# Retimed stage schedule and rebalanced SBUF/PSUM slots in the pair-pipelined MetaFormer kernel

A Trainium2 kernel in Tile, reviewed for correctness before it was run.

## The reference

~~~python
import numpy as np
import jax
import jax.numpy as jnp
def _softmax(x, axis=-1):
    return jax.nn.softmax(x, axis=axis)
def _gelu(x):
    return jax.nn.gelu(x, approximate=True)
def _silu(x):
    return jax.nn.silu(x)
def _sigmoid(x):
    return jax.nn.sigmoid(x)
def _layernorm(x, axis=-1, eps=1e-5):
    m = jnp.mean(x, axis=axis, keepdims=True)
    v = jnp.var(x, axis=axis, keepdims=True)
    return (x - m) / jnp.sqrt(v + eps)
def _scatter_add(tgt, idx, src, axis=0):
    return tgt.at[idx].add(src)
def _segment_sum(src, seg, n):
    return jax.ops.segment_sum(src, seg, n)
kernel_name = 'mk_metaformer_d2_conv_nhwc128_f57141'
def setup_inputs(seed: int = 0):
    np.random.seed(seed)
    _w = jnp.asarray
    def _rec_inputs():
        import jax
        import jax.numpy as jnp
        _gk = jax.random.key(seed)
        x = -0.0003957 + 1 * jax.random.normal(jax.random.fold_in(_gk, 1), (32, 56, 56, 128), jnp.float32)
        return x
    x = _rec_inputs()
    def _L0_conv_setup():
        import jax, jax.numpy as jnp
        import numpy as np
        from jax import lax
        EPS = 0.001
        def _sign_pm1(v):
            return jnp.where(v >= 0, jnp.ones_like(v), -jnp.ones_like(v))
        key = jax.random.key(seed)
        k1, k2 = jax.random.split(key)
        B, H, Wd, Cin, Cout, KS = (32, 56, 56, 128, 128, 3)
        x = jax.random.normal(k1, (B, H, Wd, Cin), dtype=jnp.float32)
        gamma = jnp.ones((Cin,), dtype=jnp.float32)
        beta = jnp.zeros((Cin,), dtype=jnp.float32)
        W = jax.random.normal(k2, (KS, KS, Cin, Cout), dtype=jnp.float32) * 0.1
        return {'x': x, 'gamma': gamma, 'beta': beta, 'W': W}
    _L0_conv_all = _L0_conv_setup()
    _L0_conv_in = {k: v for k, v in _L0_conv_all.items() if k in ('gamma', 'beta', 'W', )}
    del _L0_conv_all
    def _L0_ffn_setup():
        import jax, jax.numpy as jnp
        import numpy as np
        B, N, D, C, E, K = (8, 8192, 128, 128, 8, 2)
        key = jax.random.key(seed)
        k0, k1, k2 = jax.random.split(key, 3)
        x = jax.random.normal(k0, (B, N, D), dtype=jnp.float32)
        router_w = jax.random.normal(k1, (D, E), dtype=jnp.float32) * 0.05
        router_b = jnp.zeros((E,), dtype=jnp.float32)
        expert_w = jax.random.normal(k2, (E, D, C), dtype=jnp.float32) * (1.0 / np.sqrt(D))
        expert_b = jnp.zeros((E, C), dtype=jnp.float32)
        return {'x': x, 'router_w': router_w, 'router_b': router_b, 'expert_w': expert_w, 'expert_b': expert_b}
    _L0_ffn_all = _L0_ffn_setup()
    _L0_ffn_in = {k: v for k, v in _L0_ffn_all.items() if k in ('router_w', 'router_b', 'expert_w', 'expert_b', )}
    del _L0_ffn_all
    def _L1_conv_setup():
        import jax, jax.numpy as jnp
        import numpy as np
        EPS = 1e-05
        def _ln(x, g, b):
            m = jnp.mean(x, axis=-1, keepdims=True)
            v = jnp.var(x, axis=-1, keepdims=True)
            return (x - m) / jnp.sqrt(v + EPS) * g + b
        key = jax.random.key(seed)
        ks = jax.random.split(key, 16)
        B, N, CZ, C = (1, 512, 128, 16)
        s_cz = 1.0 / np.sqrt(CZ)
        s_c = 1.0 / np.sqrt(C)
        def lin(k, fan_in, shape):
            return jax.random.uniform(k, shape, jnp.float32, -1.0, 1.0) / np.sqrt(fan_in)
        return {'x': jax.random.normal(ks[0], (B, N, N, CZ), jnp.float32), 'Wa1': lin(ks[1], CZ, (CZ, C)), 'ba1': lin(ks[2], CZ, (C,)), 'Wa2': lin(ks[3], CZ, (CZ, C)), 'ba2': lin(ks[4], CZ, (C,)), 'Wb1': lin(ks[5], CZ, (CZ, C)), 'bb1': lin(ks[6], CZ, (C,)), 'Wb2': lin(ks[7], CZ, (CZ, C)), 'bb2': lin(ks[8], CZ, (C,)), 'ln2_g': jnp.ones((C,), jnp.float32), 'ln2_b': jnp.zeros((C,), jnp.float32), 'Wg': lin(ks[9], CZ, (CZ, CZ)), 'bg': lin(ks[10], CZ, (CZ,)), 'Wz': lin(ks[11], C, (C, CZ)), 'bz': lin(ks[12], C, (CZ,))}
    _L1_conv_all = _L1_conv_setup()
    _L1_conv_in = {k: v for k, v in _L1_conv_all.items() if k in ('Wa1', 'ba1', 'Wa2', 'ba2', 'Wb1', 'bb1', 'Wb2', 'bb2', 'ln2_g', 'ln2_b', 'Wg', 'bg', 'Wz', 'bz', )}
    del _L1_conv_all
    def _L1_ffn_setup():
        import jax, jax.numpy as jnp
        import numpy as np
        B, S, D, E, H, O, K = (512, 2048, 128, 64, 512, 128, 8)
        key = jax.random.key(seed)
        k0, k1, k2, k3 = jax.random.split(key, 4)
        x = jax.random.normal(k0, (B, S, D), dtype=jnp.float32)
        gate_w = jax.random.normal(k1, (E, D), dtype=jnp.float32) * (1.0 / np.sqrt(D))
        gate_b = jnp.zeros((E,), dtype=jnp.float32)
        weight1 = jax.random.uniform(k2, (E, D + 1, H), dtype=jnp.float32, minval=-1.0, maxval=1.0) * (1.0 / np.sqrt(D + 1))
        weight2 = jax.random.uniform(k3, (E, H + 1, O), dtype=jnp.float32, minval=-1.0, maxval=1.0) * (1.0 / np.sqrt(H + 1))
        return {'x': x, 'gate_w': gate_w, 'gate_b': gate_b, 'weight1': weight1, 'weight2': weight2}
    _L1_ffn_all = _L1_ffn_setup()
    _L1_ffn_in = {k: v for k, v in _L1_ffn_all.items() if k in ('gate_w', 'gate_b', 'weight1', 'weight2', )}
    del _L1_ffn_all
    return {
        "x": x,
        "L0_conv_gamma": _L0_conv_in["gamma"],
        "L0_conv_beta": _L0_conv_in["beta"],
        "L0_conv_W": _L0_conv_in["W"],
        "L0_ffn_router_w": _L0_ffn_in["router_w"],
        "L0_ffn_router_b": _L0_ffn_in["router_b"],
        "L0_ffn_expert_w": _L0_ffn_in["expert_w"],
        "L0_ffn_expert_b": _L0_ffn_in["expert_b"],
        "L1_conv_Wa1": _L1_conv_in["Wa1"],
        "L1_conv_ba1": _L1_conv_in["ba1"],
        "L1_conv_Wa2": _L1_conv_in["Wa2"],
        "L1_conv_ba2": _L1_conv_in["ba2"],
        "L1_conv_Wb1": _L1_conv_in["Wb1"],
        "L1_conv_bb1": _L1_conv_in["bb1"],
        "L1_conv_Wb2": _L1_conv_in["Wb2"],
        "L1_conv_bb2": _L1_conv_in["bb2"],
        "L1_conv_ln2_g": _L1_conv_in["ln2_g"],
        "L1_conv_ln2_b": _L1_conv_in["ln2_b"],
        "L1_conv_Wg": _L1_conv_in["Wg"],
        "L1_conv_bg": _L1_conv_in["bg"],
        "L1_conv_Wz": _L1_conv_in["Wz"],
        "L1_conv_bz": _L1_conv_in["bz"],
        "L1_ffn_gate_w": _L1_ffn_in["gate_w"],
        "L1_ffn_gate_b": _L1_ffn_in["gate_b"],
        "L1_ffn_weight1": _L1_ffn_in["weight1"],
        "L1_ffn_weight2": _L1_ffn_in["weight2"],
    }
def reference(x, L0_conv_gamma, L0_conv_beta, L0_conv_W, L0_ffn_router_w, L0_ffn_router_b, L0_ffn_expert_w, L0_ffn_expert_b, L1_conv_Wa1, L1_conv_ba1, L1_conv_Wa2, L1_conv_ba2, L1_conv_Wb1, L1_conv_bb1, L1_conv_Wb2, L1_conv_bb2, L1_conv_ln2_g, L1_conv_ln2_b, L1_conv_Wg, L1_conv_bg, L1_conv_Wz, L1_conv_bz, L1_ffn_gate_w, L1_ffn_gate_b, L1_ffn_weight1, L1_ffn_weight2):
    import jax
    import jax.numpy as jnp
    def _L0_conv_ref(x, gamma, beta, W):
        import jax, jax.numpy as jnp
        import numpy as np
        from jax import lax
        EPS = 0.001
        def _sign_pm1(v):
            return jnp.where(v >= 0, jnp.ones_like(v), -jnp.ones_like(v))
        axes = (0, 1, 2)
        mean = jnp.mean(x, axis=axes, keepdims=True)
        var = jnp.var(x, axis=axes, keepdims=True)
        x_hat = (x - mean) * lax.rsqrt(var + EPS)
        out_bn = gamma * x_hat + beta
        x_bin = _sign_pm1(out_bn)
        scale = jnp.mean(jnp.abs(W), axis=(0, 1, 2))
        W_bin = _sign_pm1(W) * scale
        x_pad = jnp.pad(x_bin, ((0, 0), (1, 1), (1, 1), (0, 0)), constant_values=1.0)
        out = lax.conv_general_dilated(x_pad, W_bin, window_strides=(1, 1), padding='VALID', dimension_numbers=('NHWC', 'HWIO', 'NHWC'))
        return out
    def _L0_ffn_ref(x, router_w, router_b, expert_w, expert_b):
        import jax, jax.numpy as jnp
        import numpy as np
        B, N, D, C, E, K = (8, 8192, 128, 128, 8, 2)
        router_probs = jax.nn.softmax(x @ router_w + router_b, axis=-1)
        top_p, top_i = jax.lax.top_k(router_probs, K)
        top_p = top_p / jnp.sum(top_p, axis=-1, keepdims=True)
        expert_out = jnp.einsum('bnd,edc->bnec', x, expert_w) + expert_b
        gathered = jnp.take_along_axis(expert_out, top_i[..., None], axis=2)
        return jnp.einsum('bnk,bnkc->bnc', top_p, gathered)
    def _L1_conv_ref(x, Wa1, ba1, Wa2, ba2, Wb1, bb1, Wb2, bb2, ln2_g, ln2_b, Wg, bg, Wz, bz):
        import jax, jax.numpy as jnp
        import numpy as np
        EPS = 1e-05
        def _ln(x, g, b):
            m = jnp.mean(x, axis=-1, keepdims=True)
            v = jnp.var(x, axis=-1, keepdims=True)
            return (x - m) / jnp.sqrt(v + EPS) * g + b
        direction = 'outgoing'
        a = jax.nn.sigmoid((x @ Wa1 + ba1) * (x @ Wa2 + ba2))
        b = jax.nn.sigmoid((x @ Wb1 + bb1) * (x @ Wb2 + bb2))
        if direction == 'incoming':
            a = jnp.swapaxes(a, 1, 2)
            b = jnp.swapaxes(b, 1, 2)
        g = jax.nn.sigmoid(x @ Wg + bg)
        z = jnp.einsum('bikc,bkjc->bijc', a, b)
        return g * (_ln(z, ln2_g, ln2_b) @ Wz + bz)
    def _L1_ffn_ref(x, gate_w, gate_b, weight1, weight2):
        import jax, jax.numpy as jnp
        import numpy as np
        B, S, D, E, H, O, K = (512, 2048, 128, 64, 512, 128, 8)
        Bn, Sn, Dn = x.shape
        logits = jnp.einsum('bsd,ed->bse', x, gate_w) + gate_b
        probs = jax.nn.softmax(logits, axis=1)
        vals, idx = jax.lax.top_k(probs.transpose(0, 2, 1), K)
        topv = vals.transpose(0, 2, 1)
        topi = idx.transpose(0, 2, 1)
        flat_idx = topi.reshape(Bn, K * E)
        gathered = jnp.take_along_axis(x, flat_idx[:, :, None], axis=1)
        gathered = gathered.reshape(Bn, K, E, Dn)
        pooled = jnp.einsum('bked,bke->bed', gathered, topv)
        ones = jnp.ones((E, Bn, 1), dtype=x.dtype)
        h = jnp.concatenate([pooled.transpose(1, 0, 2), ones], axis=-1)
        h = jax.nn.gelu(jnp.einsum('ebd,edh->ebh', h, weight1), approximate=False)
        h = jnp.concatenate([h, ones], axis=-1)
        out = jnp.einsum('ebh,eho->ebo', h, weight2)
        out = out.transpose(1, 0, 2)
        weighted = jnp.einsum('beo,bke->bkeo', out, topv).reshape(Bn, K * E, O)
        outputs = jnp.zeros((Bn, Sn, O), dtype=x.dtype)
        outputs = outputs.at[jnp.arange(Bn)[:, None], flat_idx].add(weighted)
        return outputs
    def _gn(v, G=32, eps=1e-5):
        B_, H_, W_, C_ = v.shape
        g = v.reshape(B_, H_, W_, G, C_ // G)
        m = jnp.mean(g, axis=(1, 2, 4), keepdims=True)
        s = jnp.var(g, axis=(1, 2, 4), keepdims=True)
        return ((g - m) / jnp.sqrt(s + eps)).reshape(v.shape)
    def _ln_c(v, eps=1e-6):
        m = jnp.mean(v, axis=-1, keepdims=True)
        s = jnp.var(v, axis=-1, keepdims=True)
        return (v - m) / jnp.sqrt(s + eps)
    def _ln_t(v, eps=1e-5):
        m = jnp.mean(v, axis=-1, keepdims=True)
        s = jnp.var(v, axis=-1, keepdims=True)
        return (v - m) / jnp.sqrt(s + eps)
    def _to_tokens(v):
        B_, H_, W_, C_ = v.shape
        return v.reshape(B_, H_ * W_, C_)
    def _from_tokens(t, like):
        return t.reshape(like.shape)
    x = x + _L0_conv_ref(_ln_c(x), L0_conv_gamma, L0_conv_beta, L0_conv_W)
    t = _to_tokens(x)
    t = t + _L0_ffn_ref(_ln_t(t), L0_ffn_router_w, L0_ffn_router_b, L0_ffn_expert_w, L0_ffn_expert_b)
    x = _from_tokens(t, x)
    x = x + _L1_conv_ref(_ln_c(x), L1_conv_Wa1, L1_conv_ba1, L1_conv_Wa2, L1_conv_ba2, L1_conv_Wb1, L1_conv_bb1, L1_conv_Wb2, L1_conv_bb2, L1_conv_ln2_g, L1_conv_ln2_b, L1_conv_Wg, L1_conv_bg, L1_conv_Wz, L1_conv_bz)
    t = _to_tokens(x)
    t = t + _L1_ffn_ref(_ln_t(t), L1_ffn_gate_w, L1_ffn_gate_b, L1_ffn_weight1, L1_ffn_weight2)
    x = _from_tokens(t, x)
    return x
~~~

## The kernel before

This version deadlocked:

~~~text
DeadlockException: Deadlock detected!
Tile x_126_5668 (needed by I-5669, InstDMACopy from kernel.py::198) is waiting for a slot of tag 'x' of pool 'xp' (bufs=14); all of that tag's slots are held by x_112_3849, x_113_3851, x_114_3853, x_115_3872, x_116_3913, x_117_3989, x_118_4064, x_119_4267, x_120_4432, x_121_4660, x_122_4825, x_123_5053, x_124_5256, x_125_5447.
Tile trg_0_1_4295 (needed by I-4296, InstMatmult from kernel.py::373) is waiting for a slot of tag 'sm' of pool 'ps_s' (bufs=1); all of that tag's slots are held by ps_r_0_1_4220.
Tile t_0_1_4_4349 (needed by I-4354, InstActivation from kernel.py::399) is waiting for a slot of tag 't' of pool 'mix' (bufs=2); all of that tag's slots are held by t_0_1_0_4303, t_0_1_2_4326.
Tile ps_ev_0_1_5_4361 (needed by I-4362, InstMatmult from kernel.py::395) is waiting for a slot of tag 'e' of pool 'ps_e' (bufs=3); all of that tag's slots are held by ps_ea_0_1_4_4350, ps_ea_0_1_5_4359, ps_ev_0_1_4_4352.
If the tiles on a line above must be live at the same time, raise bufs= for their tag or give some of them another tag.
  line 770, in kernel: with tile.TileContext(nc) as tc:
~~~

~~~python
from contextlib import ExitStack
import concourse.bass as bass
import concourse.tile as tile
from concourse import mybir
from concourse.masks import make_identity
from concourse._compat import with_exitstack
F32 = mybir.dt.float32
BF16 = mybir.dt.bfloat16
I32 = mybir.dt.int32
U32 = mybir.dt.uint32
AF = mybir.ActivationFunctionType
ALU = mybir.AluOpType
AX = mybir.AxisListType
PSUM = bass.MemoryType.PSUM
DRAM = bass.MemoryType.DRAM
H = 56
W = 56
C = 128
N7 = 7
UT = N7 * 128
NU = 7
NV = 8
HALF = ((0, 56), (64, 120))
LOWEST = -3.0e38
PERIOD = 14
@with_exitstack
def kernel_body(ctx: ExitStack, tc: tile.TileContext, a: dict, out: bass.AP):
    nc = tc.nc
    x = a["x"]
    B = x.shape[0]
    NP = B // 2
    T = B * H * W
    E0 = a["L0_ffn_router_w"].shape[1]
    CH = a["L1_conv_Wa1"].shape[1]
    E1, D1, HID = a["L1_ffn_weight1"].shape
    HID4 = HID // 128
    S = H * W
    K1 = 8
    NUT = NP * NU
    const = ctx.enter_context(tc.tile_pool(name="const", bufs=1))
    dram = ctx.enter_context(tc.tile_pool(name="dram", bufs=1, space=DRAM))
    ps_b = ctx.enter_context(tc.tile_pool(name="ps_b", bufs=2, space=PSUM))
    ps_e = ctx.enter_context(tc.tile_pool(name="ps_e", bufs=3, space=PSUM))
    ps_s = ctx.enter_context(tc.tile_pool(name="ps_s", bufs=1, space=PSUM))
    def ps_big(name):
        return ps_b.tile([128, 1024], F32, tag="big", name=name)
    def ps_one(name):
        return ps_e.tile([128, 512], F32, tag="e", name=name)
    def ps_sm(name):
        return ps_s.tile([128, 512], F32, tag="sm", name=name)
    def over(ap, n):
        return ap.unsqueeze(1).to_broadcast([ap.shape[0], n, ap.shape[1]])
    def along(ap, n):
        return ap.unsqueeze(2).to_broadcast([ap.shape[0], ap.shape[1], n])
    def bcast_load(name, src, parts=128):
        n = src.shape[0]
        t = const.tile([parts, n], F32, name=name)
        nc.sync.dma_start(t, src.unsqueeze(0).to_broadcast([parts, n]))
        return t
    def column(pool, name, src):
        t = pool.tile([src.shape[0], 1], F32, name=name)
        nc.sync.dma_start(t, src.unsqueeze(1))
        return t
    def units(ap):
        return ap.rearrange("(u p n) c -> u p n c", p=128, n=N7)
    ident = const.tile([128, 128], F32, name="ident")
    make_identity(nc, ident)
    minus_half = const.tile([128, W], F32, name="minus_half")
    nc.gpsimd.memset(minus_half, -0.5)
    rev = const.tile([128, E0], F32, name="rev")
    for e in range(E0):
        nc.gpsimd.memset(rev[:, e : e + 1], float(E0 - e))
    row0 = const.tile([2 * E1, 1], F32, name="row0")
    for i in range(2):
        nc.gpsimd.memset(row0[i * E1 : (i + 1) * E1, :], float(i * S))
    router_w = const.tile([C, E0], F32, name="router_w")
    router_b = bcast_load("router_b", a["L0_ffn_router_b"])
    expert_w = const.tile([C, E0 * C], F32, name="expert_w")
    expert_bd = const.tile([N7 * E0, 4, C], F32, name="expert_bd")
    nc.gpsimd.memset(expert_bd, 0.0)
    for n in range(N7):
        nc.sync.dma_start(expert_bd[n * E0 : (n + 1) * E0, n % 4, :], a["L0_ffn_expert_b"])
    def joined(name, first, second):
        t = const.tile([C, 2 * CH], F32, name=name)
        nc.sync.dma_start(t[:, :CH], first)
        nc.sync.dma_start(t[:, CH:], second)
        return t
    def joined_bias(name, first, second):
        t = const.tile([128, 2 * CH], F32, name=name)
        nc.sync.dma_start(t[:, :CH], first.unsqueeze(0).to_broadcast([128, CH]))
        nc.sync.dma_start(t[:, CH:], second.unsqueeze(0).to_broadcast([128, CH]))
        return t
    wa = joined("wa", a["L1_conv_Wa1"], a["L1_conv_Wa2"])
    wb = joined("wb", a["L1_conv_Wb1"], a["L1_conv_Wb2"])
    ba = joined_bias("ba", a["L1_conv_ba1"], a["L1_conv_ba2"])
    bb = joined_bias("bb", a["L1_conv_bb1"], a["L1_conv_bb2"])
    wg = const.tile([C, C], F32, name="wg")
    nc.sync.dma_start(wg, a["L1_conv_Wg"])
    bg = column(const, "bg", a["L1_conv_bg"])
    bz = column(const, "bz", a["L1_conv_bz"])
    gate_w = const.tile([C, E1], F32, name="gate_w")
    nc.sync.dma_start(gate_w, a["L1_ffn_gate_wT"])
    gate_b = const.tile([2 * E1, 1], F32, name="gate_b")
    for i in range(2):
        nc.sync.dma_start(gate_b[i * E1 : (i + 1) * E1, :], a["L1_ffn_gate_b"].unsqueeze(1))
    w_sign = const.tile([C, 9, C], BF16, name="w_sign")
    cv_scale = const.tile([C, 1], F32, name="cv_scale")
    cv_shift = const.tile([C, 1], F32, name="cv_shift")
    wz_bd = const.tile([128, NV, C], F32, name="wz_bd")
    nc.gpsimd.memset(wz_bd, 0.0)
    with tc.tile_pool(name="wprep", bufs=1) as wprep:
        w_raw = wprep.tile([C, 9, C], F32, name="w_raw")
        nc.sync.dma_start(w_raw, a["L0_conv_W"].rearrange("kh kw i o -> i (kh kw) o"))
        w_two = wprep.tile([C, 9, C], F32, name="w_two")
        nc.vector.tensor_scalar(w_two, w_raw, 0.0, 2.0, ALU.is_ge, ALU.mult)
        nc.vector.tensor_scalar(w_sign, w_two, -1.0, None, ALU.add)
        nc.vector.tensor_scalar(w_two, w_two, -1.0, None, ALU.add)
        nc.scalar.activation(w_raw, w_raw, AF.Abs)
        ones = wprep.tile([128, 128], F32, name="ones")
        nc.gpsimd.memset(ones, 1.0)
        ps = ps_one("ps_scale")
        for j, w in enumerate((w_raw, w_two)):
            for k in range(9):
                nc.tensor.matmul(
                    ps[:, j : j + 1], lhsT=w[:, k, :], rhs=ones[:, 0:1],
                    start=(k == 0), stop=(k == 8),
                )
        nc.vector.tensor_scalar(cv_scale, ps[:, 0:1], 2.0 / (9 * C), None, ALU.mult)
        nc.vector.tensor_scalar(cv_shift, ps[:, 1:2], -0.5, None, ALU.mult)
        nc.vector.tensor_tensor(cv_shift, cv_shift, cv_scale, ALU.mult)
        ones_c = wprep.tile([128, 128], F32, name="ones_c")
        nc.gpsimd.memset(ones_c, 1.0 / C)
        e_raw = wprep.tile([C, E0, C], F32, name="e_raw")
        nc.sync.dma_start(e_raw, a["L0_ffn_expert_w"].rearrange("e d c -> d e c"))
        r_raw = wprep.tile([C, E0], F32, name="r_raw")
        nc.sync.dma_start(r_raw, a["L0_ffn_router_w"])
        e_flat = e_raw.rearrange("d e c -> d (e c)")
        for k in range(2):
            ps = ps_one(f"ps_mean_{k}")
            nc.tensor.matmul(
                ps, lhsT=ones_c, rhs=e_flat[:, 512 * k : 512 * k + 512], start=True, stop=True
            )
            nc.vector.tensor_tensor(
                expert_w[:, 512 * k : 512 * k + 512], e_flat[:, 512 * k : 512 * k + 512], ps,
                ALU.subtract,
            )
        ps = ps_one("ps_mean_r")
        nc.tensor.matmul(ps[:, :E0], lhsT=ones_c, rhs=r_raw, start=True, stop=True)
        nc.vector.tensor_tensor(router_w, r_raw, ps[:, :E0], ALU.subtract)
        ln2_g = column(wprep, "ln2_g", a["L1_conv_ln2_g"])
        ln2_b = column(wprep, "ln2_b", a["L1_conv_ln2_b"])
        wz = wprep.tile([CH, C], F32, name="wz")
        nc.sync.dma_start(wz, a["L1_conv_Wz"])
        ps = ps_one("ps_bz")
        nc.tensor.matmul(ps[:, 0:1], lhsT=wz, rhs=ln2_b, start=True, stop=True)
        nc.vector.tensor_tensor(bz, bz, ps[:, 0:1], ALU.add)
        nc.vector.tensor_scalar(wz, wz, ln2_g, None, ALU.mult)
        for v in range(NV):
            nc.sync.dma_start(wz_bd[v * CH : (v + 1) * CH, v, :], wz)
    lnp = ctx.enter_context(tc.tile_pool(name="lnp", bufs=3))
    def inv_sqrt(dst, var, n):
        nc.gpsimd.tensor_tensor(dst, var, minus_half[:, :n], ALU.pow)
    def ln_raw(st, src):
        for k in range(src.shape[1]):
            nc.vector.bn_stats(st[:, k, :], src[:, k, :])
    def ln_small(st, eps, name, rstd, nmr=None):
        n = st.shape[1]
        q = lnp.tile([128, 2, n], F32, tag="q", name=f"q_{name}")
        diff, var = q[:, 0, :], q[:, 1, :]
        nc.vector.tensor_tensor(diff, st[:, :, 1], st[:, :, 4], ALU.subtract)
        nc.vector.tensor_tensor(var, st[:, :, 2], st[:, :, 5], ALU.add)
        nc.vector.tensor_tensor(diff, diff, diff, ALU.mult)
        nc.vector.scalar_tensor_tensor(var, diff, C / 4.0, var, ALU.mult, ALU.add)
        nc.vector.tensor_scalar(var, var, 1.0 / C, eps, ALU.mult, ALU.add)
        inv_sqrt(rstd, var, n)
        if nmr is not None:
            nc.vector.tensor_tensor(diff, st[:, :, 1], st[:, :, 4], ALU.add)
            nc.vector.scalar_tensor_tensor(nmr, diff, -0.5, rstd, ALU.mult, ALU.mult)
    def ln_apply(dst, src, rstd, nmr, engines):
        for k, e in enumerate(engines):
            r, m = rstd[:, k : k + 1], nmr[:, k : k + 1]
            if e == "A":
                nc.scalar.activation(dst[:, k, :], src[:, k, :], AF.Identity, bias=m, scale=r)
            else:
                eng = nc.vector if e == "V" else nc.gpsimd
                eng.tensor_scalar(dst[:, k, :], src[:, k, :], r, m, ALU.mult, ALU.add)
    def transposed(src, name):
        ps = ps_big(name)
        for n in range(N7):
            nc.tensor.transpose(ps[:, n * 128 : (n + 1) * 128], src[:, n, :], ident)
        return ps
    xp = ctx.enter_context(tc.tile_pool(name="xp", bufs=14))
    up = ctx.enter_context(tc.tile_pool(name="up", bufs=5))
    x_units = units(x.rearrange("b h w c -> (b h w) c"))
    out_units = units(out.rearrange("b h w c -> (b h w) c"))
    def load(g):
        t = xp.tile([128, N7, C], F32, tag="x", name=f"x_{g}")
        nc.sync.dma_start(t, x_units[g % NUT])
        return t
    def unit_tile(name):
        return up.tile([128, N7, C], F32, tag="u", name=name)
    rstd1 = const.tile([128, NUT * N7], F32, name="rstd1")
    nmr1 = const.tile([128, NUT * N7], F32, name="nmr1")
    bn_scale = const.tile([C, 1], F32, name="bn_scale")
    bn_limit = const.tile([C, 1], F32, name="bn_limit")
    with tc.tile_pool(name="p1s", bufs=1) as p1s, tc.tile_pool(name="p1", bufs=2) as p1:
        sums = p1s.tile([C, 2, NUT], F32, name="sums")
        G4 = 4
        loaded = {}
        def p1_stats(k):
            st = p1.tile([128, G4 * N7, 6], F32, tag="st", name=f"st1_{k}")
            for j in range(G4):
                g = k * G4 + j
                loaded[g] = t = load(g)
                ln_raw(st[:, j * N7 : (j + 1) * N7, :], t)
            cols = slice(k * G4 * N7, (k + 1) * G4 * N7)
            ln_small(st, 1e-6, f"1_{k}", rstd1[:, cols], nmr1[:, cols])
        def p1_sums(k):
            for j in range(G4):
                g = k * G4 + j
                y = unit_tile(f"y1_{g}")
                cols = slice(g * N7, (g + 1) * N7)
                ln_apply(y, loaded.pop(g), rstd1[:, cols], nmr1[:, cols], "PAPVPAP")
                ps = transposed(y, f"tr1_{g}")
                for s, f in enumerate((AF.Identity, AF.Square)):
                    junk = p1.tile([C, UT], BF16, tag="junk", name=f"junk_{g}_{s}")
                    nc.scalar.activation(junk, ps[:, :UT], f, accum_out=sums[:, s, g : g + 1])
        NK = NUT // G4
        for k in range(NK + 1):
            if k < NK:
                p1_stats(k)
            if k:
                p1_sums(k - 1)
        mv = p1s.tile([C, 4], F32, name="bn_mv")
        nc.vector.tensor_reduce(mv[:, 0:2], sums, AX.X, ALU.add)
        nc.vector.tensor_scalar(mv[:, 0:2], mv[:, 0:2], 1.0 / T, None, ALU.mult)
        mean, var, msq = mv[:, 0:1], mv[:, 1:2], mv[:, 2:3]
        nc.vector.tensor_tensor(msq, mean, mean, ALU.mult)
        nc.vector.tensor_tensor(var, var, msq, ALU.subtract)
        nc.vector.tensor_scalar(var, var, 0.0, 1e-3, ALU.max, ALU.add)
        gamma = column(p1s, "gamma", a["L0_conv_gamma"])
        beta = column(p1s, "beta", a["L0_conv_beta"])
        inv_sqrt(mv[:, 3:4], var, 1)
        nc.vector.tensor_tensor(bn_scale, mv[:, 3:4], gamma, ALU.mult)
        nc.vector.tensor_tensor(msq, mean, bn_scale, ALU.mult)
        nc.vector.tensor_tensor(bn_limit, msq, beta, ALU.subtract)
    y3_d = [dram.tile([2 * S, C], F32, name=f"y3_{p}") for p in range(NP)]
    pick_d = [dram.tile([2, K1, E1], F32, name=f"pick_{p}") for p in range(NP)]
    gain_d = [dram.tile([2, K1, E1], F32, name=f"gain_{p}") for p in range(NP)]
    pooled_d = [dram.tile([C, E1 * 2], F32, name=f"pooled_{p}") for p in range(NP)]
    with ExitStack() as c2:
        one = c2.enter_context(tc.tile_pool(name="one", bufs=1))
        turn = c2.enter_context(tc.tile_pool(name="turn", bufs=2))
        turn3 = c2.enter_context(tc.tile_pool(name="turn3", bufs=3))
        mix = c2.enter_context(tc.tile_pool(name="mix", bufs=2))
        small = c2.enter_context(tc.tile_pool(name="small", bufs=2))
        NF = 2
        frames = [one.tile([C, H + 2, W + 2], BF16, name=f"frame_{f}") for f in range(NF)]
        for f in frames:
            nc.gpsimd.memset(f, 1.0)
        yT = one.tile([C, 128, W], F32, name="yT")
        nc.gpsimd.memset(yT[:, H:64, :], 0.0)
        nc.gpsimd.memset(yT[:, 64 + H :, :], 0.0)
        a_bd = one.tile([128, CH, 128], F32, name="a_bd")
        nc.gpsimd.memset(a_bd, 0.0)
        live = [{} for _ in range(NP)]
        def rows_of(u):
            r0 = 16 * u
            if r0 < H < r0 + 16:
                return ((0, r0, H - r0, 0), (1, 0, r0 + 16 - H, 8 * (H - r0)))
            return ((r0 // H, r0 % H, 16, 0),)
        def fetch(p, u):
            live[p]["x", u] = load(NUT + p * NU + u)
        def sign(p, u):
            g = p * NU + u
            y = unit_tile(f"ys_{g}")
            cols = slice(g * N7, (g + 1) * N7)
            ln_apply(y, live[p]["x", u], rstd1[:, cols], nmr1[:, cols], "AAAAAAA")
            ps = transposed(y, f"trs_{g}")[:, :UT].rearrange("c (n p) -> c n p", n=N7)
            for img, r0, nr, p0 in rows_of(u):
                nc.vector.tensor_scalar(
                    frames[(2 * p + img) % NF][:, 1 + r0 : 1 + r0 + nr, 1 : 1 + W].rearrange(
                        "c r (v n) -> c r v n", n=N7
                    ),
                    ps[:, :, p0 : p0 + 8 * nr].rearrange("c n (r v) -> c r v n", v=NV),
                    bn_scale, bn_limit, ALU.mult, ALU.is_ge,
                )
        def conv(p, u):
            g = p * NU + u
            ps = ps_big(f"ps_cv_{g}")
            cv = live[p]["cv", u] = unit_tile(f"cv_{g}")
            for h in range(2):
                r0 = 16 * u + 8 * h
                img, r0 = divmod(r0, H)
                frame = frames[(2 * p + img) % NF]
                acc = ps[:, 512 * h : 512 * h + 448]
                for tap in range(9):
                    kh, kw = divmod(tap, 3)
                    nc.tensor.matmul(
                        acc.rearrange("c (r w) -> c r w", w=W), lhsT=w_sign[:, tap, :],
                        rhs=frame[:, r0 + kh : r0 + kh + 8, kw : kw + W],
                        start=(tap == 0), stop=(tap == 8),
                    )
                nc.scalar.activation(
                    cv[:, :, 64 * h : 64 * h + 64],
                    acc.rearrange("c (q n) -> c n q", n=N7), AF.Identity,
                    bias=cv_shift, scale=cv_scale,
                )
        def conv_back(p, u):
            ps = transposed(live[p].pop(("cv", u)), f"trc_{p}_{u}")
            xt = live[p]["x", u].rearrange("p n c -> p (n c)")
            nc.vector.tensor_tensor(xt, ps[:, :UT], xt, ALU.add)
        batches = ((0, 1), (2, 3), (4, 5), (6,))
        def batch_of(u):
            return u // 2, u % 2
        def moe_turn(p, u):
            m, j = batch_of(u)
            n = len(batches[m]) * N7
            if j == 0:
                live[p]["st2", m] = lnp.tile([128, n, 6], F32, tag="st", name=f"st2_{p}_{m}")
                live[p]["psr", m] = ps_sm(f"ps_r_{p}_{m}")
            xt = live[p]["x", u]
            ln_raw(live[p]["st2", m][:, j * N7 : (j + 1) * N7, :], xt)
            ps = transposed(xt, f"trm_{p}_{u}")
            xT = live[p]["xT", u] = turn.tile([C, N7, 128], F32, tag="xT", name=f"xT_{p}_{u}")
            nc.scalar.copy(xT.rearrange("c n p -> c (n p)"), ps[:, :UT])
            psr = live[p]["psr", m]
            for k in range(N7):
                c0 = (j * N7 + k) * E0
                nc.tensor.matmul(
                    psr[:, c0 : c0 + E0], lhsT=xT[:, k, :], rhs=router_w, start=True, stop=True
                )
        def top1(dst, lg, n, name):
            mk = small.tile([128, 2, n], F32, tag="mk", name=f"mk_{name}")
            m, k = mk[:, 0, :], mk[:, 1, :]
            nc.vector.tensor_reduce(m, lg, AX.X, ALU.max)
            nc.vector.tensor_tensor(dst, lg, along(m, E0), ALU.is_equal)
            nc.vector.tensor_tensor(dst, dst, over(rev, n), ALU.mult)
            nc.vector.tensor_reduce(k, dst, AX.X, ALU.max)
            nc.vector.tensor_tensor(dst, dst, along(k, E0), ALU.is_equal)
            return m
        def moe_route(p, m):
            name = f"{p}_{m}"
            n = len(batches[m]) * N7
            rstd = small.tile([128, n], F32, tag="rstd2", name=f"rstd2_{name}")
            ln_small(live[p].pop(("st2", m)), 1e-5, f"2_{name}", rstd)
            psr = live[p].pop(("psr", m))[:, : n * E0].rearrange("p (n e) -> p n e", e=E0)
            lg = small.tile([128, n, E0], F32, tag="lg", name=f"lg_{name}")
            nc.vector.tensor_tensor(lg, psr, along(rstd, E0), ALU.mult)
            nc.vector.tensor_tensor(lg, lg, over(router_b, n), ALU.add)
            k1 = small.tile([128, n, E0], F32, tag="k1", name=f"k1_{name}")
            m1 = top1(k1, lg, n, f"1_{name}")
            nc.vector.scalar_tensor_tensor(lg, k1, LOWEST, lg, ALU.mult, ALU.add)
            k2 = small.tile([128, n, E0], F32, tag="k2", name=f"k2_{name}")
            m2 = top1(k2, lg, n, f"2_{name}")
            d = small.tile([128, 3, n], F32, tag="d", name=f"d_{name}")
            nc.vector.tensor_tensor(d[:, 0, :], m1, m2, ALU.subtract)
            nc.scalar.activation(d[:, 1, :], d[:, 0, :], AF.Sigmoid)
            nc.scalar.activation(d[:, 2, :], d[:, 0, :], AF.Sigmoid, scale=-1.0)
            g = small.tile([128, n, E0], F32, tag="g", name=f"g_{name}")
            gr = small.tile([128, n, E0], F32, tag="gr", name=f"gr_{name}")
            nc.vector.tensor_tensor(g, k1, along(d[:, 1, :], E0), ALU.mult)
            nc.vector.tensor_tensor(k2, k2, along(d[:, 2, :], E0), ALU.mult)
            nc.vector.tensor_tensor(g, g, k2, ALU.add)
            nc.vector.tensor_tensor(gr, g, along(rstd, E0), ALU.mult)
            live[p]["g", m] = g, gr
        def moe_experts(p, u):
            name = f"{p}_{u}"
            m, j = batch_of(u)
            g, gr = (t[:, j * N7 : (j + 1) * N7, :] for t in live[p]["g", m])
            xt, xT = live[p]["x", u], live[p].pop(("xT", u))
            trg = ps_sm(f"trg_{name}")
            nc.tensor.transpose(trg[: N7 * E0, :128], g.rearrange("p n e -> p (n e)"), ident)
            gT = small.tile([N7 * E0, 128], F32, tag="gT", name=f"gT_{name}")
            nc.scalar.copy(gT, trg[: N7 * E0, :128])
            psb = ps_big(f"ps_gb_{name}")
            for q in range(2):
                k0, k1 = 32 * q, min(32 * q + 32, N7 * E0)
                nc.tensor.matmul(
                    psb[:, 512 * q : 512 * q + (k1 - k0) * 16], lhsT=gT[k0:k1, :],
                    rhs=expert_bd[k0:k1, : (k1 - k0) // E0, :].rearrange("k n c -> k (n c)"),
                    start=True, stop=True,
                )
            xf = xt.rearrange("p n c -> p (n c)")
            nc.vector.tensor_tensor(xf, psb[:, :UT], xf, ALU.add)
            for k0 in range(0, N7, 2):
                ks = range(k0, min(k0 + 2, N7))
                t = mix.tile([128, 2, E0, C], F32, tag="t", name=f"t_{name}_{k0}")
                for i, k in enumerate(ks):
                    pa = ps_one(f"ps_ea_{name}_{k}")
                    nc.tensor.matmul(
                        pa, lhsT=xT[:, k, :], rhs=expert_w[:, 512:], start=True, stop=True
                    )
                    pv = ps_one(f"ps_ev_{name}_{k}")
                    nc.tensor.matmul(
                        pv, lhsT=xT[:, k, :], rhs=expert_w[:, :512], start=True, stop=True
                    )
                    for e in range(4):
                        nc.scalar.activation(
                            t[:, i, 4 + e, :], pa[:, e * C : (e + 1) * C], AF.Copy,
                            scale=gr[:, k, 4 + e : 5 + e],
                        )
                    nc.vector.tensor_tensor(
                        t[:, i, 0:4, :], pv.rearrange("p (e c) -> p e c", c=C),
                        along(gr[:, k, 0:4], C), ALU.mult,
                    )
                w = len(ks)
                for d in (4, 2, 1):
                    nc.gpsimd.tensor_tensor(
                        t[:, :w, 0:d, :], t[:, :w, 0:d, :], t[:, :w, d : 2 * d, :], ALU.add
                    )
                dst = xt[:, k0 : k0 + w, :]
                nc.vector.tensor_tensor(dst, dst, t[:, :w, 0, :], ALU.add)
        def stats(p, us, eps, tag):
            n = len(us) * N7
            st = lnp.tile([128, 2 * N7, 6], F32, tag="st", name=f"st{tag}_{p}_{us[0]}")
            for j, u in enumerate(us):
                ln_raw(st[:, j * N7 : (j + 1) * N7, :], live[p]["x", u])
            rm = small.tile([128, 2, 2 * N7], F32, tag=f"rm{tag}", name=f"rm{tag}_{p}_{us[0]}")
            ln_small(st[:, :n], eps, f"{tag}_{p}_{us[0]}", rm[:, 0, :n], rm[:, 1, :n])
            for j, u in enumerate(us):
                cols = slice(j * N7, (j + 1) * N7)
                live[p][tag, u] = rm[:, 0, cols], rm[:, 1, cols]
        def tri_stats(p, m):
            stats(p, batches[m], 1e-6, "ln3")
        def tri_turn(p, u):
            y = unit_tile(f"yt_{p}_{u}")
            ln_apply(y, live[p]["x", u], *live[p].pop(("ln3", u)), "AVAVAVA")
            ps = transposed(y, f"trt_{p}_{u}")[:, :UT].rearrange("c (n p) -> c n p", n=N7)
            for img, r0, nr, p0 in rows_of(u):
                nc.scalar.copy(
                    yT[:, 64 * img + r0 : 64 * img + r0 + nr, :].rearrange(
                        "c r (v n) -> c (r v) n", n=N7
                    ),
                    ps[:, :, p0 : p0 + 8 * nr].rearrange("c n q -> c q n"),
                )
        def gated_pair(ps, bias, name):
            t = up.tile([128, 28, 2, CH], F32, tag="u", name=f"ab_{name}")
            nc.vector.tensor_tensor(
                t.rearrange("p n s c -> p n (s c)"),
                ps[:, :UT].rearrange("p (n s) -> p n s", n=28), over(bias, 28), ALU.add,
            )
            u = small.tile([128, 28, CH], F32, tag="abm", name=f"abm_{name}")
            nc.gpsimd.tensor_tensor(u, t[:, :, 0, :], t[:, :, 1, :], ALU.mult)
            return u
        def tri_b(p, h):
            if h == 0:
                live[p]["b"] = one.tile([128, CH, W], F32, tag="b", name=f"b_s_{p}")
            b_s = live[p]["b"]
            ps = ps_big(f"ps_b_{p}_{h}")
            for k in range(28):
                nc.tensor.matmul(
                    ps[:, k * 2 * CH : (k + 1) * 2 * CH], lhsT=yT[:, :, 28 * h + k], rhs=wb,
                    start=True, stop=True,
                )
            u = gated_pair(ps, bb, f"b_{p}_{h}")
            nc.scalar.activation(
                b_s[:, :, 28 * h : 28 * h + 28], u.rearrange("p w c -> p c w"), AF.Sigmoid
            )
        def tri_a(p, h):
            ps = ps_big(f"ps_ta_{p}_{h}")
            yf = yT.rearrange("c r w -> c (r w)")
            for k in range(28):
                for img in range(2):
                    r = (64 * img + 28 * h + k) * W
                    nc.tensor.matmul(
                        ps[64 * img : 64 * img + 64, k * 2 * CH : (k + 1) * 2 * CH],
                        lhsT=yf[:, r : r + 64], rhs=wa, start=True, stop=True,
                    )
            u = gated_pair(ps, ba, f"a_{p}_{h}")
            for img, (r0, r1) in enumerate(HALF):
                c0 = 64 * img + 28 * h
                nc.scalar.activation(
                    a_bd[r0:r1, :, c0 : c0 + 28], u[r0:r1].rearrange("p i c -> p c i"),
                    AF.Sigmoid,
                )
        def tri_z(p):
            b_s = live[p].pop("b")
            ps = ps_big(f"ps_z_{p}")
            for c in range(CH):
                c0 = 512 * (c // 8) + (c % 8) * W
                nc.tensor.matmul(
                    ps[:, c0 : c0 + W], lhsT=a_bd[:, c, :], rhs=b_s[:, c, :],
                    start=True, stop=True,
                )
            z4 = up.tile([128, N7, NV, CH], F32, tag="u", name=f"z_{p}")
            for k in range(2):
                nc.scalar.copy(
                    z4[:, :, :, 8 * k : 8 * k + 8],
                    ps[:, 512 * k : 512 * k + 448].rearrange("p (c v n) -> p n v c", v=NV, n=N7),
                )
            z = z4.rearrange("p n v c -> p (n v) c")
            q = small.tile([128, 3, W], F32, tag="zq", name=f"zq_{p}")
            sq = up.tile([128, W, CH], F32, tag="u", name=f"zsq_{p}")
            nc.vector.tensor_reduce(q[:, 0, :], z, AX.X, ALU.add)
            nc.vector.scalar_tensor_tensor(
                z, along(q[:, 0, :], CH), -1.0 / CH, z, ALU.mult, ALU.add
            )
            nc.scalar.activation(sq, z, AF.Square)
            nc.vector.tensor_reduce(q[:, 1, :], sq, AX.X, ALU.add)
            nc.vector.tensor_scalar(q[:, 1, :], q[:, 1, :], 1.0 / CH, 1e-5, ALU.mult, ALU.add)
            inv_sqrt(q[:, 2, :], q[:, 1, :], W)
            nc.vector.tensor_tensor(z, z, along(q[:, 2, :], CH), ALU.mult)
            tr = transposed(z4.rearrange("p n v c -> p n (v c)"), f"trz_{p}")
            zT = one.tile([128, N7, 2, H], F32, tag="zT", name=f"zT_{p}")
            nc.scalar.copy(
                zT,
                tr[:, :UT].rearrange("k (n i h) -> k n i h", n=N7, i=2)[:, :, :, :H],
            )
            live[p]["z"] = zT
        def tri_out(p, u):
            name = f"{p}_{u}"
            psg = ps_big(f"ps_g_{name}")
            sg = unit_tile(f"sg_{name}")
            for h in range(2):
                img, r0 = divmod(16 * u + 8 * h, H)
                acc = psg[:, 512 * h : 512 * h + 448]
                nc.tensor.matmul(
                    acc, lhsT=wg,
                    rhs=yT[:, 64 * img + r0 : 64 * img + r0 + 8, :].rearrange("c r w -> c (r w)"),
                    start=True, stop=True,
                )
                nc.scalar.activation(
                    sg[:, :, 64 * h : 64 * h + 64],
                    acc.rearrange("c (q n) -> c n q", n=N7), AF.Sigmoid, bias=bg,
                )
            zT = live[p]["z"].rearrange("k n i h -> k n (i h)")[:, :, 16 * u : 16 * u + 16]
            psz = ps_big(f"ps_zo_{name}")
            for h in range(2):
                acc = psz[:, 512 * h : 512 * h + 448].rearrange("c (n r v) -> c v n r", n=N7, v=4)
                for v in range(4):
                    nc.tensor.matmul(
                        acc[:, v], lhsT=wz_bd[:, 4 * h + v, :], rhs=zT, start=True, stop=True
                    )
                part = sg.rearrange("c n (r v) -> c (n r) v", v=NV)[:, :, 4 * h : 4 * h + 4]
                nc.vector.scalar_tensor_tensor(
                    part, psz[:, 512 * h : 512 * h + 448].rearrange("c (m v) -> c m v", v=4),
                    bz, part, ALU.add, ALU.mult,
                )
            ps = transposed(sg, f"tro_{name}")
            xt = live[p]["x", u].rearrange("p n c -> p (n c)")
            nc.vector.tensor_tensor(xt, ps[:, :UT], xt, ALU.add)
        leaving = ((3,), (0, 4), (1, 5), (2, 6))
        chunks = (
            ((0, (1,)), (6, (0,))), ((0, (0,)), (1, (0, 1))), ((2, (0, 1)), (3, (0, 1))),
            ((4, (0, 1)), (5, (0, 1)), (6, (1,))),
        )
        def gate_stats(p, m):
            stats(p, leaving[m], 1e-5, "ln4")
        def gate_turn(p, u):
            xt = live[p].pop(("x", u))
            nc.sync.dma_start(out_units[p * NU + u], xt)
            y = unit_tile(f"yl_{p}_{u}")
            ln_apply(y, xt, *live[p].pop(("ln4", u)), "AVAVAVA")
            nc.sync.dma_start(units(y3_d[p])[u], y)
            ps = transposed(y, f"trl_{p}_{u}")
            yl = turn3.tile([C, N7, 128], F32, tag="yl", name=f"ylT_{p}_{u}")
            nc.scalar.copy(yl.rearrange("c n p -> c (n p)"), ps[:, :UT])
            live[p]["yl", u] = yl
        def gate_logits(p, k, imgs):
            if "lg" not in live[p]:
                live[p]["lg"] = one.tile([2 * E1, S], F32, tag="lgT", name=f"lgT_{p}")
            lg = live[p]["lg"]
            ps = ps_one(f"ps_l_{p}_{k}_{imgs[0]}")
            for i in imgs:
                u, h = divmod(7 * i + k, 2)
                nc.tensor.matmul(
                    ps[i * E1 : (i + 1) * E1, :448].rearrange("e (n q) -> e n q", n=N7),
                    lhsT=gate_w, rhs=live[p]["yl", u][:, :, 64 * h : 64 * h + 64],
                    start=True, stop=True,
                )
            es = slice(imgs[0] * E1, (imgs[-1] + 1) * E1)
            nc.scalar.activation(
                lg[es, 448 * k : 448 * k + 448].rearrange("e (q n) -> e q n", n=N7),
                ps[es, :448].rearrange("e (n q) -> e q n", n=N7),
                AF.Identity, bias=gate_b[es],
            )
        def top8(p):
            lg = live[p].pop("lg")
            m8 = small.tile([2 * E1, K1], F32, tag="m8", name=f"m8_{p}")
            nc.vector.max(m8, lg)
            i8 = small.tile([2 * E1, K1], U32, tag="i8", name=f"i8_{p}")
            nc.vector.max_index(i8, m8, lg)
            q = small.tile([2 * E1, 3], F32, tag="sq", name=f"sq_{p}")
            nc.vector.tensor_scalar(q[:, 0:1], m8[:, 0:1], -1.0, None, ALU.mult)
            nc.scalar.activation(lg, lg, AF.Exp, bias=q[:, 0:1], accum_out=q[:, 1:2])
            nc.vector.reciprocal(q[:, 2:3], q[:, 1:2])
            pg = small.tile([2 * E1, 2 * K1], F32, tag="pg", name=f"pg_{p}")
            nc.scalar.activation(pg[:, K1:], m8, AF.Exp, bias=q[:, 0:1])
            nc.vector.tensor_scalar(pg[:, K1:], pg[:, K1:], q[:, 2:3], None, ALU.mult)
            near = small.tile([2 * E1, K1], I32, tag="near", name=f"near_{p}")
            nc.vector.tensor_scalar(near, i8, row0, None, ALU.add)
            nc.vector.tensor_scalar(
                pg[:, :K1], i8, row0, float(2 * p * S), ALU.add, ALU.add
            )
            live[p]["pg"] = pg
            for k in range(0, K1, 4):
                rows = up.tile([2 * E1, 4, C], F32, tag="u", name=f"rows_{p}_{k}")
                for j in range(4):
                    nc.gpsimd.indirect_dma_start(
                        out=rows[:, j, :], out_offset=None, in_=y3_d[p],
                        in_offset=bass.IndirectOffsetOnAxis(
                            ap=near[:, k + j : k + j + 1], axis=0
                        ),
                    )
                live[p]["rows", k // 4] = rows
        def pool_rows(p):
            pg = live[p]["pg"]
            acc = small.tile([2 * E1, C], F32, tag="acc", name=f"acc_{p}")
            for k in range(K1):
                row, g = live[p]["rows", k // 4][:, k % 4, :], pg[:, K1 + k : K1 + k + 1]
                if k == 0:
                    nc.vector.tensor_scalar(acc, row, g, None, ALU.mult)
                else:
                    nc.vector.scalar_tensor_tensor(acc, row, g, acc, ALU.mult, ALU.add)
            tr = ps_sm(f"tr_p_{p}")
            nc.tensor.transpose(tr[:, :128], acc, ident)
            nc.tensor.transpose(tr[: 2 * K1, 128:256], pg, ident)
            pt = small.tile([C, E1, 2], F32, tag="ptc", name=f"ptc_{p}")
            nc.scalar.copy(
                pt.rearrange("c e i -> c i e"), tr[:, :128].rearrange("c (i e) -> c i e", i=2)
            )
            nc.sync.dma_start(pooled_d[p], pt.rearrange("c e i -> c (e i)"))
            pk = small.tile([2 * K1, 2 * E1], F32, tag="pt", name=f"pt_{p}")
            nc.scalar.copy(pk, tr[: 2 * K1, 128:256])
            for k0, dst in ((0, pick_d[p]), (K1, gain_d[p])):
                nc.sync.dma_start(
                    dst.rearrange("i k e -> k i e"),
                    pk[k0 : k0 + K1, :].rearrange("k (i e) -> k i e", i=2),
                )
            live[p].clear()
        plan = []
        def put(tick, stage, *args):
            plan.append((args[0] * PERIOD + tick, len(plan), stage, args))
        for p in range(NP):
            for u in range(NU):
                t = 2 * u
                put(t - 5, fetch, p, u)
                put(t, sign, p, u)
                put(t + 2.1, conv, p, u)
                put(t + 3.1, conv_back, p, u)
                put(t + 4.1, moe_turn, p, u)
                put(t + 8.1, moe_experts, p, u)
                put(23.2 + 0.5 * u, tri_turn, p, u)
            for m, us in enumerate(batches):
                put(2 * us[-1] + 5.1, moe_route, p, m)
                put(2 * us[-1] + 10.1, tri_stats, p, m)
            for h in range(2):
                put(27 + 0.2 * h, tri_b, p, h)
                put(27.5 + 0.2 * h, tri_a, p, h)
            put(28, tri_z, p)
            t = 30.3
            for m, us in enumerate(leaving):
                for u in us:
                    put(t, tri_out, p, u)
                    t += 0.5
                put(t + 0.1, gate_stats, p, m)
                for j, u in enumerate(us):
                    put(t + 1.0 + 0.5 * j, gate_turn, p, u)
                for k, imgs in chunks[m]:
                    put(t + 2, gate_logits, p, k, imgs)
            put(t + 3, top8, p)
            put(t + 7, pool_rows, p)
        for _, _, stage, args in sorted(plan, key=lambda e: e[:2]):
            stage(*args)
    NE = 4
    HB = B // 2
    with ExitStack() as c3:
        sel = c3.enter_context(tc.tile_pool(name="sel", bufs=1))
        wp = c3.enter_context(tc.tile_pool(name="wp", bufs=3))
        hp = c3.enter_context(tc.tile_pool(name="hp", bufs=2))
        ep = c3.enter_context(tc.tile_pool(name="ep", bufs=6))
        pooled = sel.tile([C, NP, E1 * 2], F32, name="pooled")
        for p in range(NP):
            nc.sync.dma_start(pooled[:, p, :], pooled_d[p])
        picks, gains = [], []
        for h in range(2):
            pf = sel.tile([HB * K1, E1], F32, name=f"pf_{h}")
            gf = sel.tile([HB * K1, E1], F32, name=f"gf_{h}")
            for q in range(NP // 2):
                p, r = h * (NP // 2) + q, slice(q * 2 * K1, (q + 1) * 2 * K1)
                nc.sync.dma_start(pf[r, :], pick_d[p].rearrange("i k e -> (i k) e"))
                nc.sync.dma_start(gf[r, :], gain_d[p].rearrange("i k e -> (i k) e"))
            pi = sel.tile([HB * K1, E1], I32, name=f"pi_{h}")
            nc.vector.tensor_copy(pi, pf)
            picks.append(pi)
            gains.append(gf)
        tokens_out = out.rearrange("b h w c -> (b h w) c")
        for g in range(E1 // NE):
            es = slice(g * NE, (g + 1) * NE)
            w1 = wp.tile([C, NE, HID], F32, tag="w1", name=f"w1_{g}")
            nc.sync.dma_start(w1, a["L1_ffn_weight1"][es, 0:C, :].rearrange("e d h -> d e h"))
            w2 = wp.tile([128, NE, HID4, C], F32, tag="w2", name=f"w2_{g}")
            for e in range(NE):
                nc.sync.dma_start(
                    w2[:, e],
                    a["L1_ffn_weight2"][g * NE + e, 0:HID, :].rearrange("(k p) o -> p k o", p=128),
                )
            b1 = wp.tile([128, NE * HID4], F32, tag="b1", name=f"b1_{g}")
            nc.sync.dma_start(b1, a["L1_ffn_bias1"][:, g * NE * HID4 : (g + 1) * NE * HID4])
            b2 = wp.tile([128, NE, C], F32, tag="b2", name=f"b2_{g}")
            nc.sync.dma_start(
                b2, a["L1_ffn_weight2"][es, HID, :].unsqueeze(0).to_broadcast([128, NE, C])
            )
            ps = ps_one(f"ps_h_{g}")
            ph = ps.rearrange("p (k b) -> p k b", b=B)
            for e in range(NE):
                ge = g * NE + e
                for k in range(HID4):
                    nc.tensor.matmul(
                        ph[:, e * HID4 + k, :].rearrange("p (q i) -> p q i", i=2),
                        lhsT=w1[:, e, k * 128 : (k + 1) * 128],
                        rhs=pooled[:, :, 2 * ge : 2 * ge + 2], start=True, stop=True,
                    )
            hT = hp.tile([128, NE * HID4, B], F32, tag="hT", name=f"hT_{g}")
            nc.vector.tensor_tensor(hT, ph, along(b1, B), ALU.add)
            for h in range(2):
                hK = hp.tile([128, NE * HID4, HB, K1], F32, tag="hK", name=f"hK_{g}_{h}")
                nc.scalar.activation(
                    hK,
                    hT[:, :, h * HB : (h + 1) * HB].unsqueeze(3).to_broadcast(
                        [128, NE * HID4, HB, K1]
                    ),
                    AF.Gelu,
                )
                po = ps_big(f"ps_o_{g}_{h}")[:, :512].rearrange("p (e c) -> p e c", e=NE)
                for e in range(NE):
                    for k in range(HID4):
                        nc.tensor.matmul(
                            po[:, e, :],
                            lhsT=hK[:, e * HID4 + k].rearrange("p b k -> p (b k)"),
                            rhs=w2[:, e, k, :], start=(k == 0), stop=(k == HID4 - 1),
                        )
                eo = ep.tile([HB * K1, NE, C], F32, tag="eo", name=f"eo_{g}_{h}")
                nc.vector.tensor_tensor(eo, po, b2, ALU.add)
                nc.vector.tensor_tensor(eo, eo, along(gains[h][:, es], C), ALU.mult)
                for e in range(NE):
                    nc.gpsimd.indirect_dma_start(
                        out=tokens_out,
                        out_offset=bass.IndirectOffsetOnAxis(
                            ap=picks[h][:, g * NE + e : g * NE + e + 1], axis=0
                        ),
                        in_=eo[:, e, :], in_offset=None, compute_op=ALU.add,
                    )
_INS = [
    "x", "L0_conv_gamma", "L0_conv_beta", "L0_conv_W", "L0_ffn_router_w", "L0_ffn_router_b",
    "L0_ffn_expert_w", "L0_ffn_expert_b", "L1_conv_Wa1", "L1_conv_ba1", "L1_conv_Wa2",
    "L1_conv_ba2", "L1_conv_Wb1", "L1_conv_bb1", "L1_conv_Wb2", "L1_conv_bb2", "L1_conv_ln2_g",
    "L1_conv_ln2_b", "L1_conv_Wg", "L1_conv_bg", "L1_conv_Wz", "L1_conv_bz", "L1_ffn_gate_b",
    "L1_ffn_weight1", "L1_ffn_weight2",
]
def host_arrays(inputs):
    import numpy as np
    arrays = {n: np.ascontiguousarray(np.asarray(inputs[n])) for n in _INS}
    arrays["L1_ffn_gate_wT"] = np.ascontiguousarray(np.asarray(inputs["L1_ffn_gate_w"]).T)
    w1 = np.asarray(inputs["L1_ffn_weight1"])
    bias1 = w1[:, -1, :].reshape(w1.shape[0], -1, 128).transpose(2, 0, 1)
    arrays["L1_ffn_bias1"] = np.ascontiguousarray(bias1.reshape(128, -1))
    return arrays
def kernel(**inputs):
    import concourse.bacc as bacc
    from concourse.bass_utils import run_bass_kernel_spmd
    arrays = host_arrays(inputs)
    nc = bacc.Bacc("TRN2", target_bir_lowering=False, num_devices=1)
    aps = {
        n: nc.dram_tensor(f"in_{n}", v.shape, mybir.dt.from_np(v.dtype), kind="ExternalInput").ap()
        for n, v in arrays.items()
    }
    out = nc.dram_tensor("out_0", arrays["x"].shape, F32, kind="ExternalOutput").ap()
    with tile.TileContext(nc) as tc:
        kernel_body(tc, aps, out)
    r = run_bass_kernel_spmd(nc, [{f"in_{n}": v for n, v in arrays.items()}], core_ids=[0])
    return r.results[0]["out_0"]
~~~

## The change

The main pass runs sixteen image pairs through one software pipeline, ordered by a table of ticks with a period of 14. The change shortens each pair's path: it prefetches later, routes and mixes experts sooner, and brings the triangle and gate stages forward. Fewer tiles of some tags then have to be live at once. It also moves the short-lived transposes `trg` and `tr_p` off the single-bank `sm` tag, adds a fifteenth `x` buffer, and pays for part of it by keeping `abm` in a single-buffered pool.

~~~diff
--- before.py
+++ after.py
@@ -188,9 +188,9 @@
         ps = ps_big(name)
         for n in range(N7):
             nc.tensor.transpose(ps[:, n * 128 : (n + 1) * 128], src[:, n, :], ident)
         return ps
-    xp = ctx.enter_context(tc.tile_pool(name="xp", bufs=14))
+    xp = ctx.enter_context(tc.tile_pool(name="xp", bufs=15))
     up = ctx.enter_context(tc.tile_pool(name="up", bufs=5))
     x_units = units(x.rearrange("b h w c -> (b h w) c"))
     out_units = units(out.rearrange("b h w c -> (b h w) c"))
     def load(g):
@@ -368,9 +368,9 @@
             name = f"{p}_{u}"
             m, j = batch_of(u)
             g, gr = (t[:, j * N7 : (j + 1) * N7, :] for t in live[p]["g", m])
             xt, xT = live[p]["x", u], live[p].pop(("xT", u))
-            trg = ps_sm(f"trg_{name}")
+            trg = ps_one(f"trg_{name}")
             nc.tensor.transpose(trg[: N7 * E0, :128], g.rearrange("p n e -> p (n e)"), ident)
             gT = small.tile([N7 * E0, 128], F32, tag="gT", name=f"gT_{name}")
             nc.scalar.copy(gT, trg[: N7 * E0, :128])
             psb = ps_big(f"ps_gb_{name}")
@@ -439,9 +439,9 @@
             nc.vector.tensor_tensor(
                 t.rearrange("p n s c -> p n (s c)"),
                 ps[:, :UT].rearrange("p (n s) -> p n s", n=28), over(bias, 28), ALU.add,
             )
-            u = small.tile([128, 28, CH], F32, tag="abm", name=f"abm_{name}")
+            u = one.tile([128, 28, CH], F32, tag="abm", name=f"abm_{name}")
             nc.gpsimd.tensor_tensor(u, t[:, :, 0, :], t[:, :, 1, :], ALU.mult)
             return u
         def tri_b(p, h):
             if h == 0:
@@ -612,9 +612,9 @@
                 if k == 0:
                     nc.vector.tensor_scalar(acc, row, g, None, ALU.mult)
                 else:
                     nc.vector.scalar_tensor_tensor(acc, row, g, acc, ALU.mult, ALU.add)
-            tr = ps_sm(f"tr_p_{p}")
+            tr = ps_one(f"tr_p_{p}")
             nc.tensor.transpose(tr[:, :128], acc, ident)
             nc.tensor.transpose(tr[: 2 * K1, 128:256], pg, ident)
             pt = small.tile([C, E1, 2], F32, tag="ptc", name=f"ptc_{p}")
             nc.scalar.copy(
@@ -634,32 +634,32 @@
             plan.append((args[0] * PERIOD + tick, len(plan), stage, args))
         for p in range(NP):
             for u in range(NU):
                 t = 2 * u
-                put(t - 5, fetch, p, u)
+                put(t - 2, fetch, p, u)
                 put(t, sign, p, u)
                 put(t + 2.1, conv, p, u)
-                put(t + 3.1, conv_back, p, u)
-                put(t + 4.1, moe_turn, p, u)
-                put(t + 8.1, moe_experts, p, u)
-                put(23.2 + 0.5 * u, tri_turn, p, u)
+                put(t + 2.6, conv_back, p, u)
+                put(t + 3, moe_turn, p, u)
+                put(t + (6 if u % 2 == 0 and u < 6 else 5.5), moe_experts, p, u)
+                put(16.5 + 0.5 * u, tri_turn, p, u)
             for m, us in enumerate(batches):
-                put(2 * us[-1] + 5.1, moe_route, p, m)
-                put(2 * us[-1] + 10.1, tri_stats, p, m)
+                put(2 * us[-1] + 3.5, moe_route, p, m)
+                put(2 * us[-1] + 7, tri_stats, p, m)
             for h in range(2):
-                put(27 + 0.2 * h, tri_b, p, h)
-                put(27.5 + 0.2 * h, tri_a, p, h)
-            put(28, tri_z, p)
-            t = 30.3
+                put(20 + 0.2 * h, tri_b, p, h)
+                put(20.4 + 0.2 * h, tri_a, p, h)
+            put(20.8, tri_z, p)
+            t = 22.6
             for m, us in enumerate(leaving):
                 for u in us:
                     put(t, tri_out, p, u)
                     t += 0.5
                 put(t + 0.1, gate_stats, p, m)
                 for j, u in enumerate(us):
-                    put(t + 1.0 + 0.5 * j, gate_turn, p, u)
+                    put(t + 0.6 + 0.5 * j, gate_turn, p, u)
                 for k, imgs in chunks[m]:
-                    put(t + 2, gate_logits, p, k, imgs)
+                    put(t + 1.2, gate_logits, p, k, imgs)
             put(t + 3, top8, p)
             put(t + 7, pool_rows, p)
         for _, _, stage, args in sorted(plan, key=lambda e: e[:2]):
             stage(*args)
~~~

## The check

The check is the build for the chip, then a run in the instruction-level simulator with its race detector on. The run must end, and the outputs must be finite and agree with the reference within bounds. The ways it can end:

A. it passes
B. a data race: two accesses to the same memory (SBUF, PSUM or DRAM) that nothing orders, a PSUM bank conflict among them
C. a semaphore race: a wait that different increments can meet, or an increment or clear that is not ordered with a wait and can change what the wait sees
D. deadlock or hang: instructions wait on each other for ever, whether the build finds the cycle, the simulator stops, or the run times out
E. NaN or inf turns up in an output or on the way
F. wrong values: finite, but they differ from the reference by more than the check allows
G. a read of memory that was never written or still holds another tile's data, or an access out of bounds
H. the build refuses the kernel: no space, an operand or instruction that the hardware rules do not allow, or a check of the builder such as low-precision accumulation
I. the chip stops the program with an error

## The review, before the run

The main risk is slot exhaustion, since the old version died of it. If every first write finds a free slot when the code runs in written order, reordering cannot deadlock. The earliest unfinished instruction then always has its data and a slot. So the main tags are counted in tick order, relative to pair p, with pair p+1 at +14.

**`sm`, 1 slot.** Only `ps_r` is left. It is first written in `moe_turn` at 3, 7, 11, 15 and last read in `moe_route` at 5.5, 9.5, 13.5, 15.5. The next pair starts at 17. The intervals are disjoint, and the old clash with `trg` is gone.

**`e`, 3 slots.** `trg` is finished by the `gT` copy before the first `pa`. Each `k` then needs `pa` and `pv`. `ps_l` and `tr_p` live inside one stage. The most is 2.

**`xT`, 2 slots.** Lives are [3,6], [5,7.5], [7,10], [9,11.5], [11,14], [13,15.5], [15,17.5], then [17,20] for the next pair. Never more than two overlap. The 6 / 5.5 split in `moe_experts` makes this work.

**`rmln3`, 2 slots: the tightest place.** Batches 0 and 1 are written at 9 and 13. Batch 0 is last read by `tri_turn(p,1)` at 17.0. Batch 2 is first written by `tri_stats(p,2)`, also at 17. Both ticks are exact in floating point, and the sort falls back on `len(plan)`. The `tri_turn` put stands in the earlier `u` loop, so the read comes first. Batch 3 at 19 ties with `tri_turn(p,5)` the same way and is safe even without the tie-break.

**`rmln4`, 2 slots.** `gate_stats` runs at 23.2, 24.2, 25.2, 26.2, with last reads at 23.7, 25.2, 26.2, 27.2. Two at most, whichever way the near-ties fall.

**`yl`, 3 slots.** At 26.2 units 4 and 1 are live and unit 5 makes three. Units 4 and 1 end at 26.3. At 27.2 the three are 5, 2 and 6.

**`x`, 15 slots.** Fetches for p+1 fall at 12 to 24, and `gate_turn` frees pair p at 23.7 to 27.2. The peak is 13.

**`u`, 5 slots.** Two `rows` tiles live from 29.1 to 33.1, plus one `cv` and one tile inside a stage: 4. `tri_z` takes two at 20.8, after the previous pair's `rows` end at 19.1.

**Other tags.** `big` needs one at a time inside `tri_out`. `g`/`gr` need at most two. `lnp` `st` needs two of three. `abm` with one slot is consumed by the sigmoid before the next `gated_pair`. `lgT`, `zT` and `b` each end well before the next pair.

**Order of values.** `conv(p,u)` at 2u+2.1 follows `sign(p,u+1)` at 2u+2. `sign(p+1,0)` at 14 writes frame 0, while `conv(p,6)` at 14.1 reads frame 1. `moe_experts` always follows its `moe_route`. `tri_out` last reads `yT` at 25.6, and the next `tri_turn` writes it at 30.5. Every `yl` read follows its `gate_turn`.

**SBUF space.** At the main pass: const about 21.2 KB, `xp` 53.8, `up` 17.9, `one` 71.4, `turn` and `turn3` 17.9, `mix` 16.4, `small` 11.6, `lnp` 1.7. The sum is about 211.9 KB. The Trainium skill's SBUF page gives 224 KiB less 16 KiB of scratch, about 208 KiB. The change adds 3584 and saves 1792, leaving roughly 1 KB. It fits, narrowly.

**PSUM.** 4+3+1 banks, exactly eight. Each short matmul outside `ps_scale` and `po` uses `start=True, stop=True`; the groups of those two run one after another. Several share a bank, but none accumulates later, so clearing the bank's written-bits, as the Trainium skill's PSUM page describes, does no harm.

**Uninitialised reads.** `yT` padding rows and `a_bd` off-diagonals are memset. The 64-column `lhsT` in `tri_a` runs into the next row, which is written or zero. `chunks` covers all 14 parts of `lgT`. `psb` is filled to column 896.

**Numerics.** Centred router and expert weights, the 0/1 sign encoding with `cv_shift`, and sigmoid top-2 weights match the reference. Sign or routing flips near ties should be rare. The scatter-adds into `out` are unchanged, have unique rows within one DMA, and rely on Tile for order between DMAs.

Least trusted: the tie at tick 17 and the SBUF margin. Both come out right by count.

A 0.75, B 0.04, C 0.01, D 0.07, E 0.01, F 0.05, G 0.02, H 0.04, I 0.01

Forecast: A

## The result

The version passed the check. It also gave the right result on a Trainium2 chip.

## Why

The earlier version deadlocked over slots, so slots decide this case. No run leaves out a single part of the change; the effects of single slips below are worked out from the code and were not run.

**The `sm` bank.** In the old plan, `ps_r_0_1` (pair 0, batch 1) is first written in `moe_turn` of unit 2 at tick 8.1. `trg_0_1`, in `moe_experts` of unit 1 at 10.1, comes later and wants the same single slot. The slot is freed only by `moe_route` at 11.1, later still, which also needs `moe_turn` of unit 3. That stage's transpose `trm_0_3` takes a `big` slot, and in written order it follows `ps_gb_0_1`, which needs `gT` and so `trg_0_1`. The cycle closes there. The waits on `t` and `e` in the message follow from it, because the adds into `xt` stand behind the `psb` add.

Now `trg = ps_one(f"trg_{name}")` takes `trg` out of that tag. New ticks alone would not have been enough. With `trg` left on `sm`, unit 1 at 7.5 would still fall inside the life of `ps_r_0_1`, from 7 to 9.5, and `trm_0_3` at 9 would still follow `ps_gb_0_1`.

**The `x` tag.** `x_126` is the first unit of pair 2. The old plan fetched it at 23, while the first `gate_turn` of pair 0 came at 31.8, so all 14 slots were held in between. Now the next pair's fetches run from 12 to 24 and `gate_turn` frees from 23.7 on. The peak in written order is 13 of 15. By this count 14 would also do; that was not run.

**`xT`, two slots.** A life is at most three ticks (`t + 3` to `t + 6`) and a new one starts every two ticks, so never more than two are live.

**Experts after routing.** A batch of two is routed at `2 * us[-1] + 3.5`, which is 5.5 ticks after the even unit's base. Units 0, 2 and 4 therefore take 6. At 5.5 the tie would put `moe_experts` first, and `live[p]["g", m]` would not exist yet.

**`yl`, three slots, no slack.** At 26.2 units 4, 1 and 5 are live. `gate_logits` at 26.3 ends units 4 and 1, before unit 2 arrives at 26.7. Left at `t + 2`, that stage would come at 27.1, and four tiles would want three slots.

**`rmln3`, two slots.** `tri_stats(p, 2)` and the last read of batch 0 in `tri_turn(p, 1)` share tick 17. The second sort key, `len(plan)`, puts the read first. The other order would ask for a third slot, though reordering might still have rescued it.

**`abm`, one slot.** Each `gated_pair` result is read by the sigmoid of the same stage before the next call writes the tag.

**Values.** `conv` still follows the next unit's `sign`. `tri_stats` follows the batch's last `moe_experts`. `tri_out` last reads `yT` at 25.6, and the next pair writes it at 30.5.

The evidence does not settle whether the fifteenth `x` buffer or moving `tr_p` was needed. It also does not give the SBUF margin: the build shows that the tiles fit, and the review's figure is an estimate.

## On a chip

A simulator pass leaves open whether real DMA timing disturbs the accumulating scatters into `out`: the Trainium skill's DMA page says such a DMA reads and later writes its target with nothing holding the bytes in between, so a write landing there is lost. The risk rests on that page and on `compute_op=ALU.add` in the code; the chip run reported here gave the right result.

## The review in hindsight

The forecast was right. The deciding step was to count the main tags in tick order and to rest on "If every first write finds a free slot when the code runs in written order, reordering cannot deadlock." It also found two of the places without slack, `rmln3` at tick 17 and `yl` at 26.2, and closed the first with the `len(plan)` key.

One reason is wrong: "The 6 / 5.5 split in `moe_experts` makes this work", said of `xT`. An offset of 6 for every unit would also keep only two `xT` tiles live, since each life would be three ticks with a start every two. What keeps units 0, 2 and 4 from taking 5.5 is `moe_route`, which falls at their 5.5 and is put into the plan later. The review does say that `moe_experts` always follows its `moe_route`, but does not tie the split to it.

The `sm` clash is only called gone; the review does not show that retiming alone would have left it.

## What to carry to other kernels

When a software pipeline is retimed, write each tag's live intervals in the order in which the code emits the stages, every overlapping trip included, and compare the peak with `bufs`. Resolve equal ticks by the actual sort key, and check that each producer stage is emitted before its consumer. In a deadlock message with several waiters, look for any held tile whose release lies later in the code than its waiter; other lines may only follow from it. A short-lived tile should not share a single-slot tag with one that stays live across stages.
